# A change to a kernel

A Trainium2 kernel in raw Bass. Each change is traced through the code before it is run; then its result is given, and at the end why.

## The inputs

The reference program's inputs, by name, type and shape:

~~~text
L0_attn_a_hidden_states: float32 [2, 1024, 512]
L0_attn_a_Wq: float32 [512, 512]
L0_attn_a_Wc: float32 [512, 64]
L0_attn_a_Wk: float32 [64, 512]
L0_attn_a_Wv: float32 [64, 512]
L0_attn_a_Wo: float32 [512, 512]
L0_attn_b_w_attn: float32 [512, 1536]
L0_attn_b_b_attn: float32 [1536]
L0_attn_b_w_proj: float32 [512, 512]
L0_attn_b_b_proj: float32 [512]
L0_ffn_lora_A: float32 [8, 16, 512]
L0_ffn_lora_B: float32 [8, 512, 16]
L0_ffn_W: float32 [512, 512]
L0_ffn_bias: float32 [512]
L0_ffn_lora_weights: float32 [8]
~~~

## The kernel

This version passes the check below. Parts that the changes do not touch are left out, as marked.

~~~python
from contextlib import ExitStack
import numpy as np
import concourse.bass as bass
from concourse import mybir
ALU = mybir.AluOpType
ACT = mybir.ActivationFunctionType
AX = mybir.AxisListType
BF16 = mybir.dt.bfloat16
F32 = mybir.dt.float32
F32R = mybir.dt.float32r
P = 128
B, S, D = 2, 1024, 512
H, DH = 32, 16
LATENT = 64
RANKS = 128
T = B * S
TILES = T // P
CHUNK = 512
NC = T // CHUNK
TPC = CHUNK // P
KC = D // P
GH = 4
GPB = H // GH
NG = B * GPB
GD = GH * DH
VW = 32
# ... lines 27 to 31 left out
Q_PARTS = (0, 0, 0, 1, 1, 2)
K_PARTS = (0, 1, 2, 0, 1, 0)
SROWS = DH * len(Q_PARTS)
SLOTS = 3
PEELED_FRONT = 1
LOOPED = 12
def wait_past(e, sem, value):
# ... lines 39 to 56 stand in the diff
                    ).then_inc(loaded, 16)
    def load_k_row(self, e, r, k_d, g, loaded):
        e.dma_start(self.k[DH * r:DH * (r + 1), :].rearrange("d (h t) -> d h t", h=GH),
                    k_d[K_PARTS[r], bass.ds(g * GD, GD), :].rearrange("(h d) t -> d h t", d=DH),
                    ).then_inc(loaded, 16)
    def load_q(self, e, q_d, g, loaded):
        for r in range(len(Q_PARTS)):
            self.load_q_row(e, r, q_d, g, loaded)
    def load_k(self, e, k_d, g, alibi_d, loaded):
        for r in range(len(K_PARTS)):
            self.load_k_row(e, r, k_d, g, loaded)
        if self.al:
            e.dma_start(self.k[SROWS:self.crow, :], alibi_d[bass.ds(g * self.al, self.al), :]).then_inc(loaded, 16)
# ... lines 70 to 72 left out
    def set_rows(self, e, ones_d, done):
        e.dma_start(self.k[self.crow:self.rows, :], ones_d[0:3, :]).then_inc(done, 16)
        if self.al:
            e.dma_start(self.q[SROWS:self.crow, :], ones_d[0:self.al, :]).then_inc(done, 16)
    def count_loads(self, nc, ctx, name):
        self.all_loaded = ctx.enter_context(nc.semaphore(f"{name}_loaded"))
    def load_share(self, e, i, q_d, k_d, v_d, alibi_d, ones_d):
        if i < len(Q_PARTS):
            self.load_q_row(e, i, q_d, 0, self.all_loaded)
            self.load_k_row(e, i, k_d, 0, self.all_loaded)
        elif i == len(Q_PARTS):
            self.load_v(e, v_d, 0, self.all_loaded)
        else:
            self.set_rows(e, ones_d, self.all_loaded)
            if self.al:
# ... lines 88 to 94 stand in the diff
    pieces = []
    for qh in range(2):
        for h in range(GH):
            for qt in range(4 * qh, 4 * qh + 4):
                for half in range(2):
                    n = min(CHUNK, P * (qt + 1) - CHUNK * half) if causal else CHUNK
# ... lines 101 to 104 left out
    NPH = PPU * sum(qh == 0 for qh, _ in units)
    crow, rows = first.crow, first.rows
    ROWS_H = GH * 4
# ... lines 108 to 123 left out
    def turned_item(g, qh):
        if qh == 0:
            return g * ITEMS + (NPH + PPU)
        if isinstance(g, int) and g == NG - 1:
            return NG * ITEMS - 1
        return g * ITEMS + (ITEMS - 1 + PPU)
    def at_bank(g, j):
        return g if isinstance(g, int) else j + SLOTS
    def bank_of(g, j, i):
        return item(at_bank(g, j), i) % MXB
    def turned_bank(g, j, qh):
        return turned_item(at_bank(g, j), qh) % MXB
    with ExitStack() as ctx:
        def sb(name, shape, dt):
# ... lines 138 to 144 stand in the diff
        negm = sb("negm", [P, ROWS_H], F32)
        rest = sb("rest", [P, ROWS_H], F32)
        zeros = sb("zeros", [P, ROWS_H], F32)
        cparts = sb("cparts", [P, 3, ROWS_H], BF16)
        cturned = sb("cturned", [3 * ROWS_H, P], BF16)
        ps_s = ctx.enter_context(nc.psum_tensor(f"{tag}_ps_s", [P, 4, CHUNK], F32))
        ps_m = ctx.enter_context(nc.psum_tensor(f"{tag}_ps_m", [P, MXB, CHUNK], F32))
# ... lines 152 to 157 stand in the diff
        v_loaded = [sem(f"v_loaded{j}") for j in range(SLOTS)]
        piece_ready = sem("piece_ready")
        piece_taken = sem("piece_taken")
        filled = sem("filled")
# ... lines 162 to 171 left out
        def _(pool):
            for g in range(1, SLOTS):
                slots[g].load_k(pool, k_d, g, alibi_d, first_loaded[g - 1])
            for to, source in late:
                pool.dma_start(to, source).then_inc(late_loaded, 16)
            def parts_of_maxima(g, qh):
                def link(ins, n):
                    ins.then_inc(chain, 1)
# ... lines 180 to 184 left out
                link(pool.tensor_tensor(cparts[:, 0, :], negm[:, :], zeros[:, :], ALU.subtract), 1)
                link(pool.tensor_tensor(rest[:, :], negm[:, :], cparts[:, 0, :], ALU.subtract), 2)
                link(pool.tensor_tensor(cparts[:, 1, :], rest[:, :], zeros[:, :], ALU.subtract), 3)
                pool.tensor_tensor(cparts[:, 2, :], rest[:, :], cparts[:, 1, :],
                                   ALU.subtract).then_inc(parts_ready, 1)
            pool.memset(zeros[:, :], 0.0).then_inc(chain, 1)
            pool.wait_ge(chain, 1)
            for qh in range(2):
                parts_of_maxima(0, qh)
            with pool.Fori(0, NG - 2) as turn:
                for qh in range(2):
# ... lines 196 to 203 stand in the diff
                slots[j].load_q(sp, q_d, g, qk_loaded[j])
                slots[j].load_k(sp, k_d, g, alibi_d, qk_loaded[j])
                slots[j].load_v(sp, v_d, g, v_loaded[j])
            def shift_rows(g, j, qh):
                sp.wait_ge(piece_taken, turned_item(g, qh) + 1)
                half = slice(qh * GH * CHUNK, (qh + 1) * GH * CHUNK)
                sp.dma_start(slots[j].q[crow:rows, half].rearrange("w (n t) -> w n t", t=P),
                             cturned[:, :]).then_inc(shift_loaded, 16)
            def store(s, qh):
                sp.wait_ge(out_copied, 2 * s + qh + 1)
                sp.dma_start(z_d[qh, bass.ds(s * GH, GH), :], o_sb[DH:P:VW, qh, :]).then_inc(out_stored[qh], 16)
                half = slice(qh * CHUNK, (qh + 1) * CHUNK)
                for h in range(GH):
                    sp.dma_start(o_d[bass.ds(s * GD + h * DH, DH), half],
                                 o_sb[VW * h:VW * h + DH, qh, :]).then_inc(out_stored[qh], 16)
# ... lines 219 to 236 left out
            for s in range(PEELED_FRONT + LOOPED, NG):
                step(s, s % SLOTS, ahead=s + 1 < NG, loads=s + SLOTS - 1 < NG)
                if s == NG - 3:
                    for qh in range(2):
                        sp.wait_ge(out_stored[qh], output.STORES * (s + 1))
# ... lines 242 to 246 left out
        def _(pe):
# ... lines 248 to 250 left out
            def maxima(g, j, lo, hi, turn, n):
                for i in range(lo, hi):
# ... lines 253 to 260 left out
                    at = (qt // 4 * GH + h) * CHUNK + qt % 4 * P
# ... lines 262 to 269 left out
            def turn_maxima(g, j, qh):
                pe.wait_ge(parts_ready, g * 2 + (qh + 1))
                pe.wait_ge(piece_taken, turned_item(g, qh) + (1 - MXB))
                pe.matmul(ps_m[0:3 * ROWS_H, turned_bank(g, j, qh), 0:P], cparts[:, :, :].rearrange("p w n -> p (w n)"),
                          consts["ident_bf"][:, :], start=True, stop=True).then_inc(piece_ready, 1)
# ... lines 275 to 279 left out
            def scores(s, j, u, pair):
# ... lines 281 to 286 left out
                for h in (2 * pair, 2 * pair + 1):
# ... lines 288 to 292 left out
                    mm = pe.matmul(ps_s[:, h, off:CHUNK], k, q, start=not diagonal, stop=True,
                                   skip_group_check=diagonal)
                mm.then_inc(score_ready, 1)
            def values(s, j, u, turn, n):
# ... lines 297 to 303 left out
                for h in range(GH):
                    mm = pe.matmul(ps_o[VW * h:VW * (h + 1), off:CHUNK], slots[j].v[:, kt, VW * h:VW * (h + 1)],
                                   p_sb[:, (2 * u + h // 2) % NP, h % 2, off:CHUNK],
                                   start=(u == first_of[qh]), stop=(u == last_of[qh]))
                mm.then_inc(pv_done, 1)
# ... lines 309 to 335 left out
        def _(act):
            def copy_out(s, qh):
                act.wait_ge(pv_done, s * NU + (last_of[qh] + 1))
                wait_past(act, out_stored[qh], s * output.STORES)
                act.activation(o_sb[:, qh, :], ps_o[:, :], ACT.Copy).then_inc(out_copied, 1)
            def step(s):
                for u, (qh, kt) in enumerate(units):
                    off = max(0, P * kt - CHUNK * qh) if causal else 0
                    wait_past(act, pv_done, s * NU + (u - 1))
                    for pair in range(2):
                        act.wait_ge(score_ready, s * NT + (2 * u + pair + 1))
                        act.activation(p_sb[:, (2 * u + pair) % NP, :, off:CHUNK],
                                       ps_s[:, 2 * pair:2 * pair + 2, off:CHUNK], ACT.Exp,
                                       scale=scale).then_inc(exp_done, 1)
                    if u == last_of[0] + 1:
                        copy_out(s, 0)
                copy_out(s, 1)
            step(0)
            with act.Fori(0, LOOPED) as turn:
# ... lines 355 to 360 stand in the diff
                h, qt, half, keys = pieces[i]
                dve.wait_ge(piece_ready, item(g, i) + 1)
                dve.tensor_reduce(mxp[:, qt // 4, 4 * h + qt % 4, half:half + 1],
                                  ps_m[:, bank_of(g, j, i), 0:keys], AX.X, ALU.max).then_inc(piece_taken, 1)
# ... lines 365 to 403 left out
class Banks:
    def __init__(self, nc, ctx, tag, tasks):
        self.place = bank_plan(tasks)
        self.done = 0
        assert len(self.place) == len(tasks)
        self.ps = ctx.enter_context(nc.psum_tensor(f"{tag}_ps", [P, BANKS, CHUNK], F32))
        self.filled = ctx.enter_context(nc.semaphore(f"{tag}_filled"))
        self.drained = [ctx.enter_context(nc.semaphore(f"{tag}_drained{b}")) for b in range(BANKS)]
    def out(self, task):
        return self.ps[:, self.place[task][0], :]
    def wait_empty(self, pe, task):
        bank, before = self.place[task]
        if before:
            pe.wait_ge(self.drained[bank], before)
    def wait_full(self, e, task):
        bank, before = self.place[task]
        e.wait_ge(self.filled, before * BANKS + bank + 1)
    def wait_drained(self, e, task):
        bank, before = self.place[task]
        e.wait_ge(self.drained[bank], before + 1)
    def fill(self, task):
        bank, before = self.place[task]
        assert before * BANKS + bank == self.done, task
        self.done += 1
        return self.filled
    def drain(self, task):
        return self.drained[self.place[task][0]]
PARTS = 4
def store_parts(sp, q_d, k_d, c, i, parts, sem):
    b, half = c // 2, c % 2
    if i < KC:
        row = b * D + i * P
        sp.dma_start(k_d[:, row:row + P, half * CHUNK:(half + 1) * CHUNK].rearrange("w d t -> d w t"),
                     parts).then_inc(sem, 16)
    else:
        for n in range(P // GD):
            row = ((b * GPB + (i - KC) * (P // GD) + n) * 2 + half) * GD
            sp.dma_start(q_d[:, row:row + GD, :].rearrange("w d t -> d w t"),
                         parts[n * GD:(n + 1) * GD]).then_inc(sem, 16)
def stored_counts(uses):
    return 16 * (uses + uses // 2)
def wait_first_batch(sp, parts_stored, v_stored):
    for i in range(PARTS):
        sp.wait_ge(parts_stored[i], stored_counts(2 * 2 * KC // PARTS))
    for i in range(2):
        sp.wait_ge(v_stored[i], 16 * TPC)
def split_products(pe, out, lhs, rhs, pieces):
    steps = [(kc, a, b) for kc in range(pieces) for a, b in ((0, 0), (0, 1), (1, 0))]
    for n, (kc, a, b) in enumerate(steps):
        mm = pe.matmul(out, lhs[a](kc), rhs[b](kc), start=(n == 0), stop=(n == len(steps) - 1))
    return mm
class Norm:
    def __init__(self, nc, ctx, tag, x_sb, consts):
        def sb(name, shape):
            return ctx.enter_context(nc.sbuf_tensor(f"{tag}_{name}", shape, F32))
        def sem(name):
            return ctx.enter_context(nc.semaphore(f"{tag}_{name}"))
        self.x_sb, self.minus_half = x_sb, consts["minus_half"]
        self.stats = sb("stats", [P, TPC, 6])
        self.mv = sb("mv", [P, TPC, 2])
        self.var = sb("var", [P, TPC])
        self.rstd = sb("rstd", [P, TPC])
        self.xn = sb("xn", [P, TPC, D])
        self.steps = sem("norm_steps")
        self.var_ready = sem("var_ready")
        self.rstd_ready = sem("rstd_ready")
        self.xn_ready = sem("xn_ready")
        self.PER = 2 * TPC + TPC
    def vector(self, dve, nth, c, turned=None):
# ... lines 473 to 480 left out
        dve.wait_ge(self.rstd_ready, nth + 1)
        if turned:
            turned()
        for t in range(TPC):
            dve.tensor_scalar(self.xn[:, t, :], self.x_sb[:, c * TPC + t, :], self.mv[:, t, 0:1],
                              self.rstd[:, t:t + 1], ALU.subtract, ALU.mult).then_inc(self.xn_ready, 1)
    def gpsimd(self, pool, nth):
        pool.wait_ge(self.var_ready, nth + 1)
        pool.tensor_tensor(self.rstd[:, :], self.var[:, :], self.minus_half[:, 0:TPC],
                           ALU.pow).then_inc(self.rstd_ready, 1)
    def transposes(self, pe, banks, nth, tasks, ident):
        for kc, task in enumerate(tasks):
            banks.wait_empty(pe, task)
            for t in range(TPC):
                if kc == 0:
                    pe.wait_ge(self.xn_ready, nth * TPC + t + 1)
                mm = pe.transpose(banks.out(task)[:, t * P:(t + 1) * P],
                                  self.xn[:, t, kc * P:(kc + 1) * P], ident[:, :])
            mm.then_inc(banks.fill(task), 1)
def project_a(nc, env, first):
    x_sb, w, consts = env["x_sb"], env["w"], env["consts"]
# ... lines 502 to 512 left out
    MIX = 3
    CONSTS = 16 * 5
    PT = 2 * KC
    def plain(i):
        return (w_raw if i < KC else plain_q)[:, i % KC, :]
    def plain_task(c, i):
        return ("k", c, i) if i < KC else ("q", c, i - KC)
    w_raw = w["proj"]
    with ExitStack() as ctx:
        def sb(name, shape, dt=F32):
            return ctx.enter_context(nc.sbuf_tensor(f"pa_{name}", shape, dt))
        def sem(name):
# ... lines 525 to 532 stand in the diff
        rot = sb("rot", [P, P])
        xnt = sb("xnt", [P, 2, KC, CHUNK], F32R)
        xnt_low = sb("xnt_low", [P, 2, KC, CHUNK], F32R)
# ... lines 536 to 544 stand in the diff
        consts_loaded = sem("consts_loaded")
        x_loaded = [sem(f"x_loaded{c}") for c in range(NC)]
        lora_loaded = sem("lora_loaded")
        w_loaded = sem("w_loaded")
        attn_loaded = sem("attn_loaded")
        w_high_ready = sem("w_high_ready")
        w_split = sem("w_split")
        x_high_ready = sem("x_high_ready")
        table_loaded = sem("table_loaded")
        late_loaded = sem("late_loaded")
        ones_set = sem("ones_set")
# ... lines 556 to 561 left out
        parts_stored = [sem(f"parts_stored{i}") for i in range(PARTS)]
# ... lines 563 to 565 left out
        def _(sp):
            for name in ("ident", "minus_half", "ident_bf", "mask_qk", "mask_kq"):
                sp.dma_start(consts[name][:, :], env["ins"][name]).then_inc(consts_loaded, 16)
            for c in range(NC):
# ... lines 570 to 572 left out
                if c == 0:
# ... lines 574 to 577 left out
                    sp.dma_start(lora_a[:, :], env["lora_A"].rearrange("n r d -> (n r) d")).then_inc(lora_loaded, 16)
                    sp.dma_start(coef[:, :], env["lora_weights"].rearrange("(n a b) -> n a b", a=1, b=1)
                                 .broadcast_to([RANKS // DH, DH, 1])).then_inc(lora_loaded, 16)
                    sp.dma_start(w_raw[:, :, :], env["W"].rearrange("(o p) d -> p o d", p=P)).then_inc(w_loaded, 16)
# ... lines 582 to 587 left out
            late = [
# ... lines 589 to 593 left out
            for c in range(NC):
                b, half = c // 2, c % 2
                def store_v():
                    for t in range(TPC):
                        n = c * TPC + t
                        banks.wait_drained(sp, ("v", c, t))
                        sp.dma_start(
                            env["va_d"].rearrange("(g p) (k c) -> p g k c", p=P, k=8)[
                                :, b * GPB:(b + 1) * GPB, half * TPC + t, :],
                            vt[:, n % 2, :, :].rearrange("p (g h) c -> p g (h c)", h=GH)).then_inc(v_stored[n % 2], 16)
                store_v()
                for i in range(PT):
# ... lines 606 to 613 left out
                    if c == 0 and i == 0:
                        for dst, src in late:
                            sp.dma_start(dst, src).then_inc(late_loaded, 16)
                        sp.dma_start(w["bqk"][:, :], env["b_attn"][0:2 * D].rearrange("(m p) -> p m", p=P),
                                     allow_slow_non_contiguous=True).then_inc(late_loaded, 16)
            for i in range(PARTS):
                sp.wait_ge(parts_stored[i], stored_counts(NC * PT // PARTS))
            for i in range(2):
                sp.wait_ge(v_stored[i], 16 * (NC * TPC // 2))
            sp.wait_ge(late_loaded, 16 * (len(late) + 1))
            first.wait_loaded(sp)
        @block.tensor
        def _(pe):
# ... lines 627 to 629 left out
            for ot in range(KC):
                mm = pe.transpose(banks.out("loraB")[:, ot * P:(ot + 1) * P], lora_b[:, ot, :], ident[:, :])
            mm.then_inc(banks.fill("loraB"), 1)
            banks.wait_drained(pe, "loraB")
            pe.wait_ge(w_loaded, 16)
            for kc in range(KC):
# ... lines 636 to 639 left out
                mm = pe.matmul(out, lora_a[:, kc * P:(kc + 1) * P], lora_bt[:, :], start=False, stop=True,
                               skip_group_check=True)
                mm.then_inc(banks.fill(("fold", kc)), 1)
            norm.transposes(pe, banks, 0, turn_tasks[0], ident)
            pe.wait_ge(attn_loaded, 64)
            pe.wait_ge(w_split, 2)
            pe.wait_ge(table_loaded, 48)
            for c in range(NC):
                def rotated(i):
# ... lines 649 to 651 left out
                    pe.matmul(banks.out(task), rot[:, :], plain(i),
                              start=True, stop=True).then_inc(banks.fill(task), 1)
                x_parts = [lambda kc: xnt[:, c % 2, kc, :], lambda kc: xnt_low[:, c % 2, kc, :]]
                def query(m):
                    task = ("q", c, m)
                    banks.wait_empty(pe, task)
                    cols = slice(m * P, (m + 1) * P)
# ... lines 659 to 690 left out
        def _(act):
# ... lines 692 to 698 left out
            def high(c, i):
# ... lines 700 to 717 left out
            def chunk_begun(c):
                banks.wait_full(act, ("latent", c))
                act.activation(latent[:, c % 2, :], banks.out(("latent", c))[0:LATENT, :],
                               ACT.Copy).then_inc(banks.drain(("latent", c)), 1)
# ... lines 722 to 725 left out
            act.wait_ge(ones_set, 1)
            chunk_begun(0)
            for c in range(NC):
                for i in range(KC):
                    copy_plain(c, i)
                for t in range(TPC):
# ... lines 732 to 736 left out
                    act.activation(vt[:, n % 2, :, 0:DH], banks.out(task).rearrange("p (h d) -> p h d", d=DH),
                                   ACT.Copy).then_inc(banks.drain(task), 1)
# ... lines 739 to 758 left out
        def _(pool):
            pool.memset(vt[:, :, :, :], 1.0).then_inc(ones_set, 1)
            def times_cos(c, i):
                n = c * PT + i
                if n >= MIX:
                    pool.wait_ge(roped_ready, n - MIX + 1)
# ... lines 765 to 767 left out
                at = (c % 2) * CHUNK
# ... lines 769 to 772 left out
            for n, (whole, high, low) in enumerate(((w["q"], wq_high, wq_low), (w["c"], wc_high, wc_low))):
                pool.wait_ge(w_high_ready, n + 1)
                pool.tensor_tensor(low[:, :, :], whole[:, :, :], high[:, :, :].bitcast(F32), ALU.subtract).then_inc(w_split, 1)
# ... lines 776 to 782 left out
        def _(dve):
            def rope(c, i):
                n = c * PT + i
                task = ("rotated", c, i)
                at = (c % 2) * CHUNK
# ... lines 788 to 792 left out
                dve.tensor_tensor(by_sin[:, :], banks.out(task), sin[:, at:at + CHUNK],
                                  ALU.mult).then_inc(banks.drain(task), 1)
# ... lines 795 to 798 left out
            def less_high(n):
                dve.wait_ge(high_ready, n + 1)
                dve.tensor_tensor(rest[:, n % MIX, :], roped[:, n % MIX, :], parts[:, n % PARTS, 0, :],
                                  ALU.subtract).then_inc(rest_ready, 1)
            def low(n):
                dve.wait_ge(middle_ready, n + 1)
                dve.tensor_tensor(parts[:, n % PARTS, 2, :], rest[:, n % MIX, :], parts[:, n % PARTS, 1, :],
                                  ALU.subtract).then_inc(low_ready, 1)
# ... lines 807 to 809 left out
            def turned_low(c):
                for kc, task in enumerate(turn_tasks[c]):
                    dve.wait_ge(x_high_ready, c * KC + kc + 1)
                    dve.tensor_tensor(xnt_low[:, c % 2, kc, :], banks.out(task), xnt[:, c % 2, kc, :].bitcast(F32),
                                      ALU.subtract).then_inc(banks.drain(task), 1)
# ... lines 815 to 817 left out
            dve.tensor_scalar(lora_bt[:, :], banks.out("loraB"), coef[:, 0:1], LORA_SCALE,
                              ALU.mult, ALU.mult).then_inc(banks.drain("loraB"), 1)
            turned_low(0)
            normalise(1)
            for c in range(NC):
                for i in range(PT):
# ... lines 824 to 829 left out
                    if i >= 2:
                        low(n - 2)
                    if i == KC - 1 and c + 1 < NC:
                        turned_low(c + 1)
                less_high(c * PT + PT - 1)
# ... lines 835 to 841 stand in the diff
            return ctx.enter_context(nc.semaphore(f"{tag}_{name}"))
# ... lines 843 to 849 stand in the diff
        self.z_loaded = sem("z_loaded")
        self.rz_ready = sem("rz_ready")
        self.rz_stored = sem("rz_stored")
        self.o_loaded = [sem(f"o_loaded{i}") for i in range(2)]
        self.o_scaled = sem("o_scaled")
    STORES = 16 * (GH + 1)
# ... lines 856 to 858 left out
    def load_denominators(self, sp, b):
        for c in (2 * b, 2 * b + 1):
            sp.dma_start(self.z_sb[:, c, :], self.heads_of(self.z_d, c)).then_inc(self.z_loaded, 16)
# ... lines 862 to 865 left out
    def store_reciprocals(self, sp, b):
        for c in (2 * b, 2 * b + 1):
            sp.wait_ge(self.rz_ready, c + 1)
            sp.dma_start(self.heads_of(self.rz_d, c), self.rz_sb[:, c, :]).then_inc(self.rz_stored, 16)
    def load(self, sp, c):
# ... lines 871 to 875 left out
        if c:
            sp.wait_ge(self.o_scaled, KC * c)
        for kc in range(KC):
            heads = self.rz_d[half, b * H + kc * (P // DH):b * H + (kc + 1) * (P // DH), :]
            sp.dma_start(self.rzt[:, kc, :], heads.unsqueeze(1).broadcast_to([P // DH, DH, CHUNK])
                         ).then_inc(self.o_loaded[c % 2], 16)
    def scale(self, dve, c):
        dve.wait_ge(self.o_loaded[c % 2], 16 * (KC + 1) * (c // 2 + 1))
# ... lines 884 to 891 stand in the diff
    q_turns = {c: [("q_turn", c, kc) for kc in range(KC)] for c in range(NC)}
    order = []
    for k in range(STEPS):
        if k < NC:
            order += [("o", k, t) for t in range(TPC)]
        if 0 <= k - 1 < NC:
            order += f_turns[k - 1] + [("f", k - 1, t) for t in range(TPC)]
        if nxt and 0 <= k - 2 < NC:
            order += q_turns[k - 2] + [("qk", k - 2, m) for m in range(PT)] + [("v", k - 2, t) for t in range(TPC)]
    with ExitStack() as ctx:
        def sb(name, shape, dt=F32):
            return ctx.enter_context(nc.sbuf_tensor(f"{tag}_{name}", shape, dt))
        def sem(name):
# ... lines 905 to 918 stand in the diff
            middle_ready = sem("middle_ready")
            low_ready = sem("low_ready")
            parts_stored = [sem(f"parts_stored{i}") for i in range(PARTS)]
            v_stored = [sem(f"v_stored{i}") for i in range(2)]
        o_added, f_added, n = {}, {}, 0
        for k in range(STEPS):
            if k < NC and out_bias is not None:
# ... lines 926 to 930 left out
        def bias_of(i):
            return w["bqk"][:, (i + KC) % PT:(i + KC) % PT + 1]
        block = ctx.enter_context(nc.Block())
# ... lines 934 to 939 stand in the diff
            output.store_reciprocals(sp, 1)
            for k in range(STEPS):
                if k + 2 < NC:
                    banks.wait_full(sp, ("o", k, TPC - 1))
                    output.load(sp, k + 2)
                c = k - 1
                if not nxt and 0 <= c < NC:
# ... lines 947 to 951 left out
                if nxt and 0 <= c < NC:
# ... lines 953 to 963 left out
                    for t in range(TPC):
                        n = c * TPC + t
                        banks.wait_drained(sp, ("v", c, t))
                        sp.dma_start(
                            env["vb_d"].rearrange("(g p) (k c) -> p g k c", p=P, k=8)[
                                :, b * GPB:(b + 1) * GPB, half * TPC + t, :],
                            vt[:, n % 2, :, :].rearrange("p (g h) c -> p g (h c)", h=GH)).then_inc(v_stored[n % 2], 16)
            if nxt:
                first.wait_loaded(sp)
                for i in range(PARTS):
                    sp.wait_ge(parts_stored[i], stored_counts(NC * PT // PARTS))
                for i in range(2):
                    sp.wait_ge(v_stored[i], 16 * (NC * TPC // 2))
            else:
                sp.wait_ge(out_stored, 16 * TILES)
# ... lines 979 to 1022 stand in the diff
                    act.wait_ge(parts_stored[n % PARTS], stored_counts(n // PARTS))
                banks.wait_full(act, ("qk", c, i))
                act.activation(parts[:, n % PARTS, 0, :], banks.out(("qk", c, i)), ACT.Identity,
                               bias=bias_of(i)).then_inc(high_ready, 1)
            def middle(c, i):
# ... lines 1028 to 1036 stand in the diff
                    for i in range(PT):
                        high(c, i)
                        if i:
                            middle(c, i - 1)
                    middle(c, PT - 1)
# ... lines 1042 to 1047 stand in the diff
                    f_norm.gpsimd(pool, k)
                if nxt and 0 <= k - 1 < NC:
                    q_norm.gpsimd(pool, k - 1)
        @block.vector
        def _(dve):
            def residual(kind, c, bias, counts):
                for t in range(TPC):
                    task, tile = (kind, c, t), x_sb[:, c * TPC + t, :]
                    banks.wait_full(dve, task)
                    dve.tensor_tensor(tile, banks.out(task), tile, ALU.add).then_inc(banks.drain(task), 1)
                for t in range(TPC):
                    task, tile = (kind, c, t), x_sb[:, c * TPC + t, :]
# ... lines 1060 to 1064 left out
            def less_high(c, i):
                n, task = c * PT + i, ("qk", c, i)
                dve.wait_ge(high_ready, n + 1)
                if n >= MIX:
                    dve.wait_ge(low_ready, n - MIX + 1)
                dve.scalar_tensor_tensor(out=rest[:, n % MIX, :], in0=banks.out(task), scalar=bias_of(i),
                                         in1=parts[:, n % PARTS, 0, :], op0=ALU.add,
                                         op1=ALU.subtract).then_inc(banks.drain(task), 1)
            def low(c, i):
                n = c * PT + i
                dve.wait_ge(middle_ready, n + 1)
                dve.tensor_tensor(parts[:, n % PARTS, 2, :], rest[:, n % MIX, :], parts[:, n % PARTS, 1, :],
                                  ALU.subtract).then_inc(low_ready, 1)
            def value(c, t):
                n, task = c * TPC + t, ("v", c, t)
                if n >= 2:
                    dve.wait_ge(v_stored[n % 2], 16 * (n // 2))
                banks.wait_full(dve, task)
# ... lines 1083 to 1100 stand in the diff
                if nxt and 0 <= c < NC:
                    for i in range(PT):
                        less_high(c, i)
                        if i:
                            low(c, i - 1)
                    low(c, PT - 1)
                    for t in range(TPC):
                        value(c, t)
def build(nc, ins, out):
    env = {
        "x": ins["L0_attn_a_hidden_states"].rearrange("b s d -> (b s) d"),
        "out": out.rearrange("b s d -> (b s) d"),
        "Wq": ins["L0_attn_a_Wq"], "Wc": ins["L0_attn_a_Wc"], "Wk": ins["L0_attn_a_Wk"],
        "Wv": ins["L0_attn_a_Wv"], "Wo": ins["L0_attn_a_Wo"],
        "w_attn": ins["L0_attn_b_w_attn"], "b_attn": ins["L0_attn_b_b_attn"],
# ... lines 1116 to 1120 left out
    for a in "ab":
        env[f"q{a}_d"] = nc.dram_tensor(f"q{a}_parts", [3, 2 * B * D, CHUNK], BF16).ap()
        env[f"k{a}_d"] = nc.dram_tensor(f"k{a}_parts", [3, B * D, S], BF16).ap()
        env[f"v{a}_d"] = nc.dram_tensor(f"v{a}_groups", [NG * P, 8 * GH * VW], F32).ap()
        env[f"o{a}_d"] = nc.dram_tensor(f"o{a}_sums", [B * D, S], F32).ap()
        env[f"z{a}_d"] = nc.dram_tensor(f"z{a}_sums", [2, B * H, CHUNK], F32).ap()
        env[f"rz{a}_d"] = nc.dram_tensor(f"z{a}_reciprocals", [2, B * H, CHUNK], F32).ap()
    with ExitStack() as ctx:
        def sb(name, shape, dt=F32):
# ... lines 1130 to 1136 stand in the diff
        consts = env["consts"] = {
            "ident": sb("ident", [P, P]), "minus_half": sb("minus_half", [P, 8]),
# ... lines 1139 to 1146 stand in the diff
            w = env["w"]
            for name, shape in (("q", [P, KC, D]), ("c", [P, KC, LATENT]), ("k", [LATENT, D]), ("v", [LATENT, D])):
# ... lines 1149 to 1166 stand in the diff
    low = (x - high.astype(np.float32) - middle.astype(np.float32)).astype(dtype)
    return high, middle, low
def shape_constants():
    bf16 = np.dtype("bfloat16")
    inv_freq = (1.0 / np.float32(10000.0) ** (np.arange(0, DH, 2, dtype=np.float32) / np.float32(DH))).astype(np.float32)
    freqs = np.arange(S, dtype=np.float32)[:, None] * inv_freq
# ... lines 1173 to 1184 left out
    parts = np.stack(in_parts(ramp, bf16), axis=1)
    alibi = parts.reshape(GPB, GH, 3, S).transpose(0, 2, 1, 3).reshape(GPB * 3, GH * S)
# ... lines 1187 to 1201 left out
def kernel(**inputs):
# ... lines 1203 to 1207 left out
    arrays, ins = {}, {}
    for name, a in host.items():
        arrays[f"in_{name}"] = a
        ins[name] = nc.dram_tensor(f"in_{name}", a.shape, mybir.dt.from_np(a.dtype), kind="ExternalInput").ap()
# ... lines 1212 to 1215 left out
~~~

## The check

Each version is built for the chip and then run in the instruction-level simulator with its race detector on. The run must end, and the outputs must be finite and agree with the reference within bounds. A version can fail by a data race, a semaphore race, a deadlock, NaN or inf, wrong values, a read of memory that it has not written, or a refusal by the build. The simulator fills memory that was never written with NaN and refuses most reads of bytes that still belong to an earlier tile.

## Change 1, to the kernel above

~~~diff
--- before.py
+++ after.py
@@ -39,18 +39,17 @@
     if not isinstance(value, int) or value > 0:
         e.wait_ge(sem, value)
 class Slot:
-    def __init__(self, nc, ctx, name, rows, like=None):
+    QK_WORDS = GH * S // 2
+    V_WORDS = 8 * GH * VW
+    WORDS = 2 * QK_WORDS + V_WORDS
+    def __init__(self, memory, rows, v_memory=None):
         self.rows = rows
         self.crow = rows - 3
         self.al = self.crow - SROWS
-        if like is None:
-            self.q = ctx.enter_context(nc.sbuf_tensor(f"{name}_q", [rows, GH * S], BF16))
-            self.k = ctx.enter_context(nc.sbuf_tensor(f"{name}_k", [rows, GH * S], BF16))
-            self.v = ctx.enter_context(nc.sbuf_tensor(f"{name}_v", [P, 8, GH * VW], F32))
-        else:
-            self.q, self.k, self.v = like.q, like.k, like.v
-    def with_rows(self, rows):
-        return Slot(None, None, None, rows, like=self)
+        n = self.QK_WORDS
+        self.q = memory[0:rows, 0:n].bitcast(BF16)
+        self.k = memory[0:rows, n:2 * n].bitcast(BF16)
+        self.v = (memory[:, 2 * n:self.WORDS] if v_memory is None else v_memory).rearrange("p (k c) -> p k c", k=8)
     def load_q_row(self, e, r, q_d, g, loaded):
         e.dma_start(self.q[DH * r:DH * (r + 1), :].rearrange("d (n t) -> d n t", t=CHUNK),
                     q_d[Q_PARTS[r], bass.ds(g * 2 * GD, 2 * GD), :].rearrange("(n d) t -> d n t", d=DH),
@@ -88,7 +87,7 @@
                 e.dma_start(self.k[SROWS:self.crow, :], alibi_d[0:self.al, :]).then_inc(self.all_loaded, 16)
     def wait_loaded(self, e):
         e.wait_ge(self.all_loaded, 16 * (len(Q_PARTS) + len(K_PARTS) + 2 + (2 if self.al else 0)))
-def attention(nc, tag, causal, scale, consts, q_d, k_d, v_d, o_d, z_d, alibi_d, ones_d, first, output, late):
+def attention(nc, tag, causal, scale, consts, q_d, k_d, v_d, o_d, z_d, alibi_d, ones_d, memories, first, output, late, to_split):
     units = [(qh, kt) for qh in range(2) for kt in range((4 * (qh + 1)) if causal else 8)]
     NU = len(units)
     LEAD = 13 if causal else 11
@@ -138,7 +137,8 @@
             return ctx.enter_context(nc.sbuf_tensor(f"{tag}_{name}", shape, dt))
         def sem(name):
             return ctx.enter_context(nc.semaphore(f"{tag}_{name}"))
-        slots = [first] + [Slot(nc, ctx, f"{tag}_{j}", rows) for j in range(1, SLOTS)]
+        memories = memories + [sb(f"slot{n}", [P, Slot.WORDS], F32) for n in range(SLOTS - 1 - len(memories))]
+        slots = [first] + [Slot(memory, rows) for memory in memories]
         p_sb = sb("p", [P, NP, 2, CHUNK], F32)
         o_sb, out_stored = output.sums, output.sums_stored
         mxp = sb("mxp", [P, 2, ROWS_H, 2], F32)
@@ -152,6 +152,9 @@
         ps_o = ctx.enter_context(nc.psum_tensor(f"{tag}_ps_o", [P, CHUNK], F32))
         if late:
             late_loaded = sem("late_loaded")
+        if to_split:
+            w_high_ready = sem("w_high_ready")
+            w_split = sem("w_split")
         rows_set = sem("rows_set")
         qk_loaded = [sem(f"qk_loaded{j}") for j in range(SLOTS)]
         first_loaded = [sem(f"first_loaded{j}") for j in range(1, SLOTS)]
@@ -196,8 +199,13 @@
                     parts_of_maxima(turn + 1, qh)
             for qh in range(2):
                 parts_of_maxima(NG - 1, qh)
-            if late:
-                pool.wait_ge(late_loaded, 16 * len(late))
+            pool.wait_ge(late_loaded, 16 * len(late))
+            for n, (whole, high, low_part) in enumerate(to_split):
+                pool.wait_ge(w_high_ready, n + 1)
+                pool.tensor_tensor(low_part[:, :, :], whole[:, :, :], high[:, :, :].bitcast(F32),
+                                   ALU.subtract).then_inc(w_split, 1)
+            if to_split:
+                pool.wait_ge(w_split, len(to_split))
         @block.sync
         def _(sp):
             def load(g, j):
@@ -355,6 +363,10 @@
                 step(turn + PEELED_FRONT)
             for s in range(PEELED_FRONT + LOOPED, NG):
                 step(s)
+                if s == NG - 3 and to_split:
+                    act.wait_ge(late_loaded, 16 * len(late))
+                    for whole, high, _ in to_split:
+                        act.activation(high[:, :, :], whole[:, :, :], ACT.Copy).then_inc(w_high_ready, 1)
         @block.vector
         def _(dve):
             def reduce_piece(g, j, i):
@@ -525,8 +537,6 @@
             return ctx.enter_context(nc.semaphore(f"pa_{name}"))
         banks = Banks(nc, ctx, "pa", order)
         norm = Norm(nc, ctx, "pa", x_sb, consts)
-        lora_a = sb("lora_a", [RANKS, D])
-        lora_b = sb("lora_b", [P, KC, RANKS])
         coef = sb("coef", [RANKS, 1])
         cos = sb("cos", [P, S])
         sin = sb("sin", [P, S])
@@ -536,9 +546,12 @@
         wq_high, wq_low = sb("wq_high", [P, KC, D], F32R), sb("wq_low", [P, KC, D], F32R)
         wc_high, wc_low = sb("wc_high", [P, KC, LATENT], F32R), sb("wc_low", [P, KC, LATENT], F32R)
         latent = sb("latent", [LATENT, 2, CHUNK])
-        spare = w["qkv"][:, :, :].rearrange("p k (n t) -> p (k n) t", t=CHUNK)
-        plain_q, by_cos, roped = spare[:, 0:KC], spare[:, KC:KC + MIX], spare[:, KC + MIX:KC + 2 * MIX]
-        by_sin, lora_bt = spare[:, KC + 2 * MIX, :], spare[:, KC + 2 * MIX + 1, :]
+        early = env["o_memory"][:, :].rearrange("p (n t) -> p n t", t=CHUNK)
+        plain_q, by_cos = early[:, 0:KC], early[:, KC:KC + MIX]
+        lora_bt = early[:, KC + MIX, :]
+        lora_a, lora_b = early[:, 1, :], early[:, 2, :].rearrange("p (k r) -> p k r", k=KC)
+        roped = sb("roped", [P, MIX, CHUNK])
+        by_sin = w["q"][:, MIX, :]
         vt = w["o"][:, :, :].rearrange("p k (b c) -> p (k b) c", c=VW).rearrange("p (a h) c -> p a h c", a=2)
         rest = w["q"]
         parts = sb("parts", [P, PARTS, 3, CHUNK], BF16)
@@ -835,7 +848,7 @@
                 low(c * PT + PT - 2)
                 low(c * PT + PT - 1)
 class Output:
-    def __init__(self, nc, ctx, tag, o_d, z_d, rz_d):
+    def __init__(self, nc, ctx, tag, o_d, z_d, rz_d, o_memory=None):
         def sb(name, shape):
             return ctx.enter_context(nc.sbuf_tensor(f"{tag}_{name}", shape, F32))
         def sem(name):
@@ -843,7 +856,8 @@
         self.o_d, self.z_d, self.rz_d = o_d, z_d, rz_d
         self.z_sb = sb("z", [P, NC, P])
         self.rz_sb = sb("rz", [P, NC, P])
-        self.o_sb = sb("o_t", [P, 2, KC, CHUNK])
+        self.o_sb = (sb("o_t", [P, 2 * KC * CHUNK]) if o_memory is None else o_memory
+                     )[:, :].rearrange("p (a k t) -> p a k t", a=2, k=KC)
         self.rzt = sb("rzt", [P, KC, CHUNK])
         self.sums = sb("sums", [P, 2, CHUNK])
         self.sums_stored = [sem(f"sums_stored{qh}") for qh in range(2)]
@@ -884,8 +898,9 @@
         for kc in range(KC):
             dve.tensor_tensor(self.o_sb[:, c % 2, kc, :], self.o_sb[:, c % 2, kc, :], self.rzt[:, kc, :],
                               ALU.mult).then_inc(self.o_scaled, 1)
-def output_and_ffn(nc, env, tag, output, w_out, out_bias, nxt, first=None):
+def output_and_ffn(nc, env, tag, output, w_out, out_bias, nxt, w_eff, first=None):
     x_sb, w, consts = env["x_sb"], env["w"], env["consts"]
+    fast = len(w_out) > 1
     STEPS = NC + (2 if nxt else 1)
     MIX, PT = 3, 2 * KC
     f_turns = {c: [("f_turn", c, kc) for kc in range(KC)] for c in range(NC)}
@@ -905,14 +920,28 @@
             return ctx.enter_context(nc.semaphore(f"{tag}_{name}"))
         banks = Banks(nc, ctx, tag, order)
         f_norm = Norm(nc, ctx, tag + "_f", x_sb, consts)
-        f_xnt = sb("f_xnt", [P, KC, CHUNK])
+        if fast:
+            o_parts = [sb(f"o_part{n}", [P, KC, CHUNK], F32R) for n in range(2)]
+            o_high_ready = sem("o_high_ready")
+            o_split = sem("o_split")
+            f_xnt = [sb(f"f_xnt{n}", [P, KC, CHUNK], F32R) for n in range(2)]
+        else:
+            f_xnt = [sb("f_xnt", [P, KC, CHUNK])]
+        turned_high = sem("turned_high")
         added = sem("added")
         out_stored = sem("out_stored")
         if nxt:
             q_norm = Norm(nc, ctx, tag + "_q", x_sb, consts)
-            q_xnt = sb("q_xnt", [P, KC, CHUNK])
-            rest = sb("rest", [P, MIX, CHUNK])
-            parts = sb("parts", [P, PARTS, 3, CHUNK], BF16)
+            q_xnt = [sb(f"q_xnt{n}", [P, KC, CHUNK], F32R) for n in range(2)]
+            w_qkv = [sb(f"w_qkv{n}", [P, KC, 3 * D], F32R) for n in range(2)]
+            memory, words = env["slot_memory"], MIX * CHUNK
+            rest = memory[:, 0:words].rearrange("p (m t) -> p m t", m=MIX)
+            parts = memory[:, words:3 * words].bitcast(BF16).rearrange("p (a w t) -> p a w t", a=PARTS, w=3)
+            w_whole = [memory[:, 3 * D * n:3 * D * (n + 1)] for n in range(3)] + [
+                       w["proj"][:, :, :].rearrange("p k n -> p (k n)")[:, 0:3 * D]]
+            w_loaded = sem("w_loaded")
+            w_high_ready = sem("w_high_ready")
+            w_split = sem("w_split")
             vt = w["proj"][:, :, :].rearrange("p k (b c) -> p (k b) c", c=VW).rearrange("p (a h) c -> p a h c", a=2)
             ones_set = sem("ones_set")
             high_ready = sem("high_ready")
@@ -934,6 +963,9 @@
         @block.sync
         def _(sp):
             output.load(sp, 1)
+            if nxt:
+                for kc in range(KC):
+                    sp.dma_start(w_whole[kc], env["w_attn"][kc * P:(kc + 1) * P, :]).then_inc(w_loaded, 16)
             for qh in range(2):
                 sp.wait_ge(output.sums_stored[qh], output.STORES * NG)
             output.load_denominators(sp, 1)
@@ -979,44 +1011,50 @@
         @block.tensor
         def _(pe):
             ident = consts["ident"]
-            def natural(kind, c, lhs, weights):
+            def natural(kind, c, lhs, weights, cols=slice(0, D)):
                 for t in range(TPC):
                     task = (kind, c, t)
                     banks.wait_empty(pe, task)
-                    for kc in range(KC):
-                        mm = pe.matmul(banks.out(task), lhs(kc)[:, t * P:(t + 1) * P], weights(kc),
-                                       start=(kc == 0), stop=(kc == KC - 1))
+                    tokens = slice(t * P, (t + 1) * P)
+                    if len(weights) > 1:
+                        mm = split_products(pe, banks.out(task), [lambda kc, x=x: x[:, kc, tokens] for x in lhs],
+                                            [lambda kc, x=x: x[:, kc, cols] for x in weights], KC)
+                    else:
+                        for kc in range(KC):
+                            mm = pe.matmul(banks.out(task), lhs[0][:, kc, tokens], weights[0][:, kc, cols],
+                                           start=(kc == 0), stop=(kc == KC - 1))
                     mm.then_inc(banks.fill(task), 1)
             for k in range(STEPS):
                 if k < NC:
-                    pe.wait_ge(output.o_scaled, KC * (k + 1))
-                    natural("o", k, lambda kc: output.o_sb[:, k % 2, kc, :], lambda kc: w_out[:, kc, :])
+                    pe.wait_ge(o_split if fast else output.o_scaled, KC * (k + 1))
+                    natural("o", k, o_parts if fast else [output.o_sb[:, k % 2]], w_out)
                 c = k - 1
                 if 0 <= c < NC:
                     f_norm.transposes(pe, banks, c, f_turns[c], ident)
                     for task in f_turns[c]:
                         banks.wait_drained(pe, task)
-                    natural("f", c, lambda kc: f_xnt[:, kc, :], lambda kc: w["eff"][:, kc, :])
+                    natural("f", c, f_xnt, w_eff)
                 c = k - 2
                 if nxt and 0 <= c < NC:
+                    if c == 0:
+                        pe.wait_ge(w_split, KC)
                     q_norm.transposes(pe, banks, c, q_turns[c], ident)
                     for task in q_turns[c]:
                         banks.wait_drained(pe, task)
                     for m in range(PT):
                         task = ("qk", c, m)
                         banks.wait_empty(pe, task)
-                        for kc in range(KC):
-                            at = (m + KC) % PT * P
-                            mm = pe.matmul(banks.out(task), w["qkv"][:, kc, at:at + P],
-                                           q_xnt[:, kc, :], start=(kc == 0), stop=(kc == KC - 1))
-                        mm.then_inc(banks.fill(task), 1)
-                    natural("v", c, lambda kc: q_xnt[:, kc, :], lambda kc: w["qkv"][:, kc, 2 * D:3 * D])
+                        at = (m + KC) % PT * P
+                        split_products(pe, banks.out(task), [lambda kc, x=x: x[:, kc, at:at + P] for x in w_qkv],
+                                       [lambda kc, x=x: x[:, kc, :] for x in q_xnt], KC).then_inc(banks.fill(task), 1)
+                    natural("v", c, q_xnt, w_qkv, slice(2 * D, 3 * D))
         @block.scalar
         def _(act):
             def turned(xnt, tasks):
                 for kc, task in enumerate(tasks):
                     banks.wait_full(act, task)
-                    act.activation(xnt[:, kc, :], banks.out(task), ACT.Copy).then_inc(banks.drain(task), 1)
+                    act.activation(xnt[0][:, kc, :], banks.out(task),
+                                   ACT.Copy).then_inc(turned_high if len(xnt) > 1 else banks.drain(task), 1)
             def high(c, i):
                 n = c * PT + i
                 if n >= PARTS:
@@ -1028,9 +1066,24 @@
                 n = c * PT + i
                 banks.wait_drained(act, ("qk", c, i))
                 act.activation(parts[:, n % PARTS, 1, :], rest[:, n % MIX, :], ACT.Copy).then_inc(middle_ready, 1)
+            if nxt:
+                act.wait_ge(w_loaded, 16 * KC)
+                for kc in range(KC):
+                    act.activation(w_qkv[0][:, kc, :], w_whole[kc], ACT.Copy).then_inc(w_high_ready, 1)
+            def output_high(k):
+                for kc in range(KC):
+                    act.wait_ge(output.o_scaled, KC * k + kc + 1)
+                    if k and kc == 0:
+                        banks.wait_full(act, ("o", k - 1, TPC - 1))
+                    act.activation(o_parts[0][:, kc, :], output.o_sb[:, k % 2, kc, :],
+                                   ACT.Copy).then_inc(o_high_ready, 1)
+            if fast:
+                output_high(0)
             for k in range(STEPS):
                 if 0 <= k - 1 < NC:
                     turned(f_xnt, f_turns[k - 1])
+                if fast and k + 1 < NC:
+                    output_high(k + 1)
                 c = k - 2
                 if nxt and 0 <= c < NC:
                     turned(q_xnt, q_turns[c])
@@ -1042,6 +1095,7 @@
         @block.gpsimd
         def _(pool):
             if nxt:
+                pool.wait_ge(w_split, KC)
                 pool.memset(vt[:, :, :, :], 1.0).then_inc(ones_set, 1)
             for k in range(STEPS):
                 if k < NC:
@@ -1083,18 +1137,42 @@
                 dve.tensor_tensor(vt[:, n % 2, :, 0:DH], banks.out(task).rearrange("p (h d) -> p h d", d=DH),
                                   w["bv"][:, :].rearrange("p (h d) -> p h d", d=DH),
                                   ALU.add).then_inc(banks.drain(task), 1)
+            def turned_low(xnt, nth, tasks):
+                for kc, task in enumerate(tasks):
+                    dve.wait_ge(turned_high, nth * KC + kc + 1)
+                    dve.tensor_tensor(xnt[1][:, kc, :], banks.out(task), xnt[0][:, kc, :].bitcast(F32),
+                                      ALU.subtract).then_inc(banks.drain(task), 1)
+            def output_low(k):
+                for kc in range(KC):
+                    dve.wait_ge(o_high_ready, KC * k + kc + 1)
+                    dve.tensor_tensor(o_parts[1][:, kc, :], output.o_sb[:, k % 2, kc, :],
+                                      o_parts[0][:, kc, :].bitcast(F32), ALU.subtract).then_inc(o_split, 1)
+            if fast:
+                output_low(0)
             output.reciprocals(dve, 1)
-            if nxt:
-                dve.wait_ge(ones_set, 1)
             for k in range(STEPS):
                 if k + 1 < NC:
                     output.scale(dve, k + 1)
+                if nxt and k == 1:
+                    for kc in range(KC):
+                        dve.wait_ge(w_high_ready, kc + 1)
+                        dve.tensor_tensor(w_qkv[1][:, kc, :], w_whole[kc], w_qkv[0][:, kc, :].bitcast(F32),
+                                          ALU.subtract).then_inc(w_split, 1)
+                    dve.wait_ge(ones_set, 1)
                 if k < NC:
                     residual("o", k, out_bias, o_added)
+                if fast and 0 <= k - 1 < NC:
+                    turned_low(f_xnt, k - 1, f_turns[k - 1])
+                if k < NC:
                     f_norm.vector(dve, k, k, k and (lambda: banks.wait_full(dve, f_turns[k - 1][-1])))
+                if fast and k + 1 < NC:
+                    output_low(k + 1)
                 c = k - 1
                 if 0 <= c < NC:
                     residual("f", c, w["bias"], f_added)
+                if nxt and 0 <= k - 2 < NC:
+                    turned_low(q_xnt, k - 2, q_turns[k - 2])
+                if 0 <= c < NC:
                     if nxt:
                         q_norm.vector(dve, c, c, c and (lambda: banks.wait_full(dve, q_turns[c - 1][-1])))
                 c = k - 2
@@ -1130,7 +1208,7 @@
             return ctx.enter_context(nc.sbuf_tensor(name, shape, dt))
         env["x_sb"] = sb("x_sb", [P, TILES, D])
         env["w"] = {
-            "o": sb("w_o", [P, KC, D]), "eff": sb("w_eff", [P, KC, D]), "qkv": sb("w_qkv", [P, KC, 3 * D]),
+            "o": sb("w_o", [P, KC, D]), "eff": sb("w_eff", [P, KC, D]),
             "proj": sb("w_proj", [P, KC, D]), "bqk": sb("b_qk", [P, 2 * KC]), "bv": sb("b_v", [P, D]),
             "bias": sb("b_ffn", [P, D]), "bproj": sb("b_proj", [P, D]),
         }
@@ -1139,8 +1217,11 @@
             "ident_bf": sb("ident_bf", [P, P], BF16), "mask_qk": sb("mask_qk", [P, P], BF16),
             "mask_kq": sb("mask_kq", [P, P], BF16),
         }
-        first_b = Slot(nc, ctx, "first", SROWS + 6)
-        first = first_b.with_rows(SROWS + 3)
+        env["slot_memory"] = sb("slot_memory", [P, Slot.WORDS])
+        env["o_memory"] = sb("o_memory", [P, 2 * Slot.QK_WORDS])
+        v_memory = sb("v_memory", [P, Slot.V_WORDS])
+        first = Slot(env["slot_memory"], SROWS + 3)
+        first_b = Slot(env["o_memory"], SROWS + 6, v_memory[:, :])
         first.count_loads(nc, ctx, "first_a")
         first_b.count_loads(nc, ctx, "first_b")
         with ExitStack() as early:
@@ -1149,18 +1230,20 @@
                 w[name] = early.enter_context(nc.sbuf_tensor(f"w_{name}", shape, F32))
             project_a(nc, env, first)
         with ExitStack() as both:
-            output = Output(nc, both, "out_a", env["oa_d"], env["za_d"], env["rza_d"])
+            output = Output(nc, both, "out_a", env["oa_d"], env["za_d"], env["rza_d"], env["o_memory"])
             attention(nc, "a", False, DH ** -0.5, consts, env["qa_d"], env["ka_d"], env["va_d"],
-                      env["oa_d"], env["za_d"], None, ins["ones"], first, output,
-                      [(env["w"]["o"][:, :, :], env["Wo"].rearrange("(k p) n -> p k n", p=P)),
-                       (env["w"]["qkv"][:, :, :], env["w_attn"].rearrange("(k p) n -> p k n", p=P))])
-            output_and_ffn(nc, env, "mid", output, env["w"]["o"], None, True, first_b)
+                      env["oa_d"], env["za_d"], None, ins["ones"], [], first, output,
+                      [(env["w"]["o"][:, :, :], env["Wo"].rearrange("(k p) n -> p k n", p=P))], [])
+            output_and_ffn(nc, env, "mid", output, [env["w"]["o"]], None, True, [env["w"]["eff"]], first_b)
         with ExitStack() as both:
             output = Output(nc, both, "out_b", env["ob_d"], env["zb_d"], env["rzb_d"])
+            split = {name: [both.enter_context(nc.sbuf_tensor(f"w_{name}_{part}", [P, KC, D], F32R))
+                            for part in ("high", "low")] for name in ("proj", "eff")}
             attention(nc, "b", True, 1.0 / DH, consts, env["qb_d"], env["kb_d"], env["vb_d"],
-                      env["ob_d"], env["zb_d"], ins["alibi"], ins["ones"], first_b, output,
-                      [(env["w"]["proj"][:, :, :], env["w_proj"].rearrange("(k p) n -> p k n", p=P))])
-            output_and_ffn(nc, env, "fin", output, env["w"]["proj"], env["w"]["bproj"], False)
+                      env["ob_d"], env["zb_d"], ins["alibi"], ins["ones"], [env["slot_memory"]], first_b, output,
+                      [(env["w"]["proj"][:, :, :], env["w_proj"].rearrange("(k p) n -> p k n", p=P))],
+                      [(env["w"][name], *split[name]) for name in ("proj", "eff")])
+            output_and_ffn(nc, env, "fin", output, split["proj"], env["w"]["bproj"], False, w_eff=split["eff"])
 def in_parts(x, dtype):
     high = x.astype(dtype)
     middle = (x - high.astype(np.float32)).astype(dtype)
~~~

### Trace

1. The hunks, in order.
- `Slot`: q, k and v become views of F32 memory. QK_WORDS = 2048, V_WORDS = 1024, WORDS = 5120.
- `attention`: takes `memories` and `to_split`. It adds `w_high_ready` and `w_split`, GpSimd subtractions and ScalarE copies.
- `project_a`: `lora_a`, `lora_b`, `plain_q`, `by_cos` and `lora_bt` move into `o_memory`; `by_sin` moves to `w["q"][:, 3]`; `roped` gets its own tensor.
- `Output`: `o_sb` may be a view of `o_memory`.
- `output_and_ffn`: F32R pairs for o, f_xnt, q_xnt and w_qkv. `rest`, `parts` and `w_whole[0..2]` lie in `slot_memory`. New semaphores are `turned_high`, `o_high_ready`, `o_split`, `w_loaded`, `w_high_ready` and `w_split`. All five engine streams change.
- `build`: w_qkv goes; `slot_memory`, `o_memory` and `v_memory` come; `split` is added.

2. View sizes. One q row is 4·1024 bf16 = 2048 words, so q and k fill words 0 to 4095 and v fills 4096 to 5119. `o_memory` has 4096 words, and `o_sb` needs 2·4·512 = 4096. In mid, `rest` is words 0 to 1535. `parts` is words 1536 to 4607, which is 6144 bf16 = 4·3·512. `w_whole[0..2]` ends at 4608. All of these fit.

3. Space in mid, since the growth is large. In bytes per partition:
- x_sb 32768; w 24576 + 32 + 6144 = 30752; consts 1312; the three memories 20480 + 16384 + 4096 = 40960. Base 105792.
- Output a without `o_t`: 2048 + 2048 + 8192 + 4096 = 16384, giving 122176.
- Two norms 16704, f_xnt 8192, q_xnt 16384, w_qkv 49152, giving 212608.
The Trainium skill's SBUF page gives about 208 KiB usable. The sum is just under.

4. Space elsewhere. In fin: 105792 + 32768 (Output b with `o_t`) + 32768 (split) + 8352 + 16384 + 16384 = 212448, which fits. In attention b: 171328 + one slot of 20480 = 191808, plus p of NP·4096 and under 1 KiB of small tensors. NP is left out, so that total cannot be formed. In project_a: 105792 + 13312 + 90788 = 209892, which fits.

5. Does `plain_q` overwrite `lora_a` or `lora_b` in `early[:, 1]` and `early[:, 2]` too soon? They are read by the "loraB" transposes and the fold matmuls. The `("q", c, m)` projection that fills `plain_q` follows the fold and `norm.transposes(pe, banks, 0, ...)` on the tensor queue, whose matmuls complete in program order. ScalarE's copy of that bank needs its fill. `lora_bt` is `early[:, 7]`, outside `plain_q` and `by_cos` (4 to 6). No overlap in time follows from the printed lines.

6. Does `by_sin` in `w["q"][:, 3]` destroy weights still being split? `by_sin` is written from `banks.out(("rotated", c, i))`. The tensor engine passes `pe.wait_ge(w_split, 2)` before the chunk loop, so both GpSimd subtractions that read `whole` are complete. `rest` uses only indices 0 to 2 of the same tensor.

7. Mid, the weights' path. Sync issues four loads into `w_whole[kc]`, bringing `w_loaded` to 64. ScalarE waits for `16 * KC` = 64 and writes `w_qkv[0]`, bringing `w_high_ready` to 4. VectorE writes `w_qkv[1]` only under `if nxt and k == 1:`, bringing `w_split` to 4. `parts` is overwritten only after "qk" fills, and the tensor engine passes `pe.wait_ge(w_split, KC)` before those. `rest` is written by VectorE at k = 2, after its `less_high` waits on `high_ready`, which again lies behind a "qk" fill. Those overlays are ordered.

8. The fourth piece lies in `w["proj"]`, which `vt` covers as well. The memset of ones is therefore put behind `pool.wait_ge(w_split, KC)`. Can that wait be met? The GpSimd stream in mid is: `pool.wait_ge(w_split, KC)`, then `pool.memset(vt[:, :, :, :], 1.0).then_inc(ones_set, 1)`, then `for k in range(STEPS):` with `f_norm.gpsimd(pool, k)` for k < NC. At the start `w_split` = 0, so the queue stands at its first instruction.

9. VectorE in mid, by hand. `fast` is False, since `w_out` has one entry, so no `output_low`. `output.reciprocals(dve, 1)` runs. At k = 0: `output.scale(dve, 1)`; the k == 1 block is skipped; `residual("o", 0, ...)` waits for the o banks; then `f_norm.vector(dve, 0, 0, ...)`. Inside it stands `dve.wait_ge(self.rstd_ready, nth + 1)`, which is `rstd_ready >= 1`. The only increment of `rstd_ready` is in `Norm.gpsimd`: `ALU.pow).then_inc(self.rstd_ready, 1)`, reached for `f_norm` only through `f_norm.gpsimd(pool, 0)`, behind the blocked wait.

10. Could another engine raise `w_split` first? In mid the name is incremented only by the VectorE block at k == 1. The tensor engine only waits on it, and ScalarE raises `w_high_ready`. The attention block's `w_split` is a different semaphore, made only if `to_split`, and attention a passes `[]`. So GpSimd needs VectorE at k = 1, and VectorE at k = 0 needs GpSimd. The cycle closes on every schedule: `rstd_ready` stays 0 and `w_split` stays 0. Each engine has its own in-order instruction stream and semaphores are the only link, as the Trainium skill's architecture page says, so nothing passes the wait.

11. Remaining places. First slot b now overlays `o_sb` in `o_memory`. Its loads in mid would follow `wait_first_batch`, whose counts need stores of chunks 0 and 1. Chunk 1's "qk" matmuls follow `natural("o", 3, ...)` on the tensor queue, so `o_sb` is read out by then; the exact load lines are left out. In fin, `output_high(k + 1)` waits for the last o bank of step k before overwriting `o_parts[0]`, and `output_low` waits for `o_high_ready`, so the pair is ordered. There `nxt` is False, so the wait of step 8 does not exist.

12. In attention b the split reads `w["proj"]` after `act.wait_ge(late_loaded, 16 * len(late))`. GpSimd follows `w_high_ready`, n + 1 by n + 1, and ends on `w_split` = 2. These operands are SBUF only, which GpSimd may access. No cycle appears there.

13. Weighing. No size or operand fault is shown ahead of the run; the mid space sum is tight but under. The certain fault is in mid: `pool.wait_ge(w_split, KC)` stands before `f_norm.gpsimd(pool, 0)`, while the increments of `w_split` stand behind VectorE's wait for that step. It is met before any later numerical result. The forecast is a deadlock in the first `output_and_ffn`.

Verdict before the run: it deadlocks (chance of passing: 2 in 100).

### Result

The version deadlocked.

~~~text
DeadlockException: Deadlock detected!
simulate(): machine quiescent with 70 timeline(s) still parked — deadlock:
  core 0 I-7206: parked on SemWait { wait: SyncWait { sync_type: semaphore, id: 148, ant_name: Some("out_a_o_scaled"), wait_mode: sem_ge_imm, wait_value: Some(12), wait_reg: None }, receive_overhead_ns: 0 }
  core 0 I-7389: parked on SemWait { wait: SyncWait { sync_type: semaphore, id: 182, ant_name: Some("mid_f_xn_ready"), wait_mode: sem_ge_imm, wait_value: Some(1), wait_reg: None }, receive_overhead_ns: 29 }
~~~

## Trying a fix

Steps 8 to 10 found it. `mid_f_xn_ready` >= 1 is the tensor queue at chunk 0's transposes. `out_a_o_scaled` >= 12 is `output.load(sp, 3)`, stuck at 8. The memset must follow `f_norm.gpsimd(pool, 0)` but precede `f_norm.gpsimd(pool, 1)`, since VectorE awaits `ones_set` at k == 1.

~~~diff
--- before.py
+++ after.py
@@ -1095,8 +1095,8 @@
         @block.gpsimd
         def _(pool):
-            if nxt:
-                pool.wait_ge(w_split, KC)
-                pool.memset(vt[:, :, :, :], 1.0).then_inc(ones_set, 1)
             for k in range(STEPS):
+                if nxt and k == 1:
+                    pool.wait_ge(w_split, KC)
+                    pool.memset(vt[:, :, :, :], 1.0).then_inc(ones_set, 1)
                 if k < NC:
                     f_norm.gpsimd(pool, k)
~~~

GpSimd now serves norm 0 first, so VectorE reaches k == 1, raises `w_split` to 4 and gets `ones_set` before it needs norm 1. The memset still follows every read of the fourth weight piece. No count or space changes. The remaining risk is a fault the deadlock hid: the `o_memory` overlay by slot b, whose load lines are left out, or the split paths in fin. Chance of passing: 84 in 100.

The patched version passed the check.

The run confirms that the deadlock is gone and that no further fault shows under the check; the patched version was not run on a chip. The patch cures the fault and takes back no part of the change. It gives up little: GpSimd's memset now stands before `f_norm.gpsimd(pool, 1)`, and VectorE still waits for `ones_set` at k == 1, although `value` first needs `vt` at k = 2. No other printed place needs the same mend.

## Why change 1 failed

The deciding rule is from the code: no wait may need an increment that stands behind it. The kernel before the change did the memset at once, because the attention weights had their own `w["qkv"]` and `vt` held no pending data. The Trainium skill's overview gives each engine its own stream, joined by semaphores only.

On a chip. The failing version would hang too (not run).

The trace in hindsight. The forecast was right. Steps 8 to 10 decided it: GpSimd's first wait, VectorE's stop on `rstd_ready` at k = 0, and the absence of another increment of `w_split` in `mid`. The totals 212608, 212448 and 209892 recount. The patched version keeps these layouts and passes, which settles the doubt over space, the unformed total for attention b included. Step 5 rested partly on the left-out `copy_plain` and fold lines, and step 11 on left-out load lines; the patched version has both overlays unchanged.

To carry over. When a new semaphore wait is put into an engine's stream, for example to order the initialising write of a reused buffer, check that the increments awaited do not need, directly or through another engine, work that stands behind the wait in that stream; when the wait is moved, check every wait that needs the work behind it as well.
